# A change to a kernel

A Trainium2 kernel in raw Bass. Each change is traced through the code before it is run; then its result is given, and at the end why.

## The inputs

The reference program's inputs, by name, type and shape:

~~~text
x: float32 [3125, 64]
src: int32 [103125]
dst: int32 [103125]
edge_attr_64: float32 [103125, 64]
edge_attr_9: float32 [103125, 9]
L0_gnn_W_l: float32 [64, 64]
L0_gnn_b_l: float32 [64]
L0_gnn_W_r: float32 [64, 64]
L0_gnn_gamma: float32 [64]
L0_gnn_beta: float32 [64]
L1_gnn_W: float32 [64, 64]
L1_gnn_b: float32 [64]
L2_gnn_Wq: float32 [64, 128]
L2_gnn_Cqk: float32 [64, 9, 128]
L2_gnn_Cv: float32 [64, 9, 128]
L2_gnn_k_w1: float32 [64, 64]
L2_gnn_k_b1: float32 [64]
L2_gnn_k_w2: float32 [64, 128]
L2_gnn_k_b2: float32 [128]
L2_gnn_v_w1: float32 [64, 64]
L2_gnn_v_b1: float32 [64]
L2_gnn_v_w2: float32 [64, 128]
L2_gnn_v_b2: float32 [128]
L2_gnn_W_out: float32 [128, 64]
L2_gnn_W_self: float32 [64, 64]
L2_gnn_gamma: float32 [64]
L2_gnn_beta: float32 [64]
L3_gnn_W_msg: float32 [128, 64]
L3_gnn_b_msg: float32 [64]
L3_gnn_W_upd: float32 [128, 64]
L3_gnn_b_upd: float32 [64]
~~~

## The kernel

This version passes the check below. Parts that the changes do not touch are left out, as marked.

~~~python
from contextlib import ExitStack
import concourse.bass as bass
from concourse import mybir
F32 = mybir.dt.float32
F32R = mybir.dt.float32r
BF16 = mybir.dt.bfloat16
I32 = mybir.dt.int32
ALU = mybir.AluOpType
ACT = mybir.ActivationFunctionType
AX_X = mybir.AxisListType.X
P = 128
D = 64
N = 3125
E = 103125
TG = 4
GE = TG * P
G = 2 * (-(-E // (2 * GE)))
T = G * TG
EP = T * P
NB = 26
NP = NB * P
PADN = 3200
NC = 8
CW = NP // NC
# ... lines 25 to 33 left out
class Phase:
    sems = []
    def __init__(self, nc, ctx, name):
        self.nc, self.ctx, self.name = nc, ctx, name
    def sem(self, name):
        handle = self.nc.alloc_semaphore(f"{self.name}_{name}")
        self.sems.append(handle)
        return handle
    def sb(self, name, shape, dt=F32):
        return self.ctx.enter_context(self.nc.sbuf_tensor(f"{self.name}_{name}", shape, dt))
    def ps(self, name, shape):
        return self.ctx.enter_context(self.nc.psum_tensor(f"{self.name}_{name}", shape, F32))
def recycle(nc):
    nc.clear_and_free_semaphores(Phase.sems)
    Phase.sems.clear()
    nc.all_engine_barrier()
def setup(nc, dram, sb):
    with ExitStack() as ctx:
        ph = Phase(nc, ctx, "setup")
        loaded = ph.sem("loaded")
# ... lines 54 to 63 left out
        split = ph.sem("split")
        line_cur = ph.sb("line_cur", [P, T], I32)
        line_scaled = ph.sb("line_scaled", [P, T])
        before = ph.sb("before", [1, 1])
        dst_f = ph.sb("dst_f", [P, T])
# ... lines 69 to 74 stand in the diff
            (sb["src_i"][:, 0:T], dram["src_tab"]), (sb["dst_i"][:], dram["dst_tab"]),
            (line_cur[:], dram["dst_line"].rearrange("(p t) -> p t", p=P)),
            (sb["x_t"][:], dram["x_t"]),
        ]
        for name in ("L0_W_l", "L0_W_r", "L1_W", "L2_Wq", "L2_W_out", "L2_W_self"):
# ... lines 80 to 87 stand in the diff
        loads.append((sb["L2_w2"][D:2 * D, :], dram["L2_v_w2"]))
        loads.append((sb["L2_k_b2"][:], dram["L2_k_b2"].rearrange("(p a) -> p a", a=1)))
        loads.append((sb["L2_v_b2"][:], dram["L2_v_b2"].rearrange("(p a) -> p a", a=1)))
        for name in ("L2_Cqk", "L2_Cv"):
            loads.append((paths[name][:, 0:4, :], dram[name][0:4 * P, :].rearrange("(c p) o -> p c o", p=P)))
            loads.append((paths[name][0:D, 4, :], dram[name][4 * P:, :]))
            loads.append((paths[name][D:P, 4, :], dram[name][4 * P:, :]))
        loads.append((sb["L3_W_msg"][:, 0:D], dram["L3_W_msg"][0:D, :]))
        loads.append((sb["L3_W_msg"][:, D:2 * D], dram["L3_W_msg"][D:2 * D, :]))
        loads.append((sb["L3_b_msg"][:], dram["L3_b_msg"].partition_broadcast(P)))
        loads.append((sb["L3_W_upd_x"][:], dram["L3_W_upd"][0:D, :]))
# ... lines 99 to 110 stand in the diff
                      allow_small_or_imprecise_dtypes=True).then_inc(iota_done, 1)
            pool.iota(sb["iota_col"][:], [[0, 1]], base=0, channel_multiplier=1,
                      allow_small_or_imprecise_dtypes=True).then_inc(iota_done, 1)
# ... lines 114 to 131 left out
        def _(dve):
# ... lines 133 to 135 left out
            dve.wait_ge(loaded, 16 * len(loads))
            dve.tensor_copy(dst_f[:], sb["dst_i"][:]).then_inc(dst_float, 1)
            for k, name in enumerate(("L2_Cqk", "L2_Cv")):
# ... lines 139 to 144 stand in the diff
            dve.wait_ge(step, 3)
            dve.tensor_copy(sb["src_hi"][:], tmp_i[:]).then_inc(step, 1)
# ... lines 147 to 153 left out
            half = T // 2
            dve.memset(sb["src_i"][:, T:], 0).then_inc(tables_done, 1)
            for k in range(2):
                cols = slice(k * half, (k + 1) * half)
                dve.tensor_tensor(sb["dst_local"][:, cols], dst_f[:, cols], base_ps[:, k, 0:half],
                                  ALU.subtract).then_inc(tables_done, 1)
                dve.tensor_scalar(sb["node_of_part"][:, cols], base_ps[:, k, 0:half], sb["iota_col"][:, 0:1],
                                  DST_SCALE, ALU.add, ALU.mult).then_inc(tables_done, 1)
        @block.tensor
        def _(pe):
            pe.wait_ge(step, 2)
            pe.wait_ge(dst_float, 1)
            half = T // 2
            for k in range(2):
                mm = nc.tensor.matmul(base_ps[:, k, 0:half], first_row[:], dst_f[:, k * half:(k + 1) * half],
                                      start=True, stop=True)
            mm.then_inc(base_bcast, 1)
# ... lines 171 to 174 left out
def sum_loop(nc, name, dram_table, sb, acc, counts):
    M = D + 1 if counts else D
    with ExitStack() as ctx:
        ph = Phase(nc, ctx, name)
# ... lines 179 to 198 left out
        block = ctx.enter_context(nc.Block())
        @block.scalar
        def _(act):
            def stage(g, n, p, first):
                if not first:
                    act.wait_ge(rows_in[p], 64 * n)
                nc.scalar.copy(idx[p][:], sb["src_i"][:, bass.ds(TG * g, TG)]).then_inc(idx_ready[p], 1)
            for p in range(2):
                stage(p, 0, p, True)
            with act.Fori(1, G // 2) as n:
                for p in range(2):
                    stage(2 * n + p, n, p, False)
        @block.gpsimd
        def _(pool):
            pool.wait_ge(ones_set, 2)
            def gather(g, n, p, first):
                pool.wait_ge(idx_ready[p], n + 1)
                if not first:
                    pool.wait_ge(sums_ready, g - 1)
                pool.sem_inc(pool_go, 1)
                for t in range(TG):
                    pool.indirect_dma_start(
                        rows[p][:, t, 0:D], None, dram_table,
                        bass.IndirectOffsetOnAxis(ap=idx[p][:, t:t + 1], axis=0)).then_inc(rows_in[p], 16)
            for p in range(2):
                gather(p, 0, p, True)
            with pool.Fori(1, G // 2) as n:
                for p in range(2):
                    gather(2 * n + p, n, p, False)
# ... lines 228 to 276 left out
        def _(pe):
# ... lines 278 to 295 left out
            with pe.Fori(1, G // 2) as n:
# ... lines 297 to 301 left out
        if counts:
            @block.sync
            def _(sp):
                sp.wait_ge(hist_copied, 1)
                sp.dma_start(dram_deg_of(sb), sb["out_deg"][:]).then_inc(sb["deg_out_sem"], 16)
                sp.wait_ge(sb["deg_out_sem"], 16)
def dram_deg_of(sb):
    return sb["dram_out_deg"].rearrange("(a b) -> a b", a=NB)
def chunks(ps, rows=D):
# ... lines 311 to 316 stand in the diff
    for c in range(NC):
        for k, (w, x) in enumerate(terms):
# ... lines 319 to 321 left out
def count_reciprocals(nc, sb):
    with ExitStack() as ctx:
        ph = Phase(nc, ctx, "counts")
        spread, deg_in, clamped, rec_done, done = (ph.sem(n) for n in ("spread", "deg_in", "clamped", "rec_done", "done"))
        deg = ph.sb("deg", [P, NP])
        rec = ph.sb("rec", [P, NP])
        ps = ph.ps("ps", [P, NC, 512])
        block = ctx.enter_context(nc.Block())
        @block.sync
        def _(sp):
            sp.dma_start(deg[D:P, :], sb["dram_out_deg"].partition_broadcast(D)).then_inc(deg_in, 16)
        @block.tensor
        def _(pe):
            node_products(nc, ps, [(sb["cnt_spread"][:], sb["acc"][0:D + 1, :])]).then_inc(spread, 1)
        @block.vector
        def _(dve):
            dve.wait_ge(deg_in, 16)
            dve.tensor_scalar(deg[D:P, :], deg[D:P, :], 1.0, None, ALU.max).then_inc(clamped, 1)
            dve.wait_ge(spread, 1)
            dve.tensor_scalar(nodes(deg), chunks(ps), 1.0, None, ALU.max).then_inc(clamped, 1)
            dve.wait_ge(clamped, 2)
# ... lines 343 to 352 stand in the diff
                cols = slice(c * CW, (c + 1) * CW)
                act.wait_ge(rec_done, c + 1)
                nc.scalar.activation(sb["rsqrt_in"][:, cols], rec[0:D, cols], ACT.Sqrt).then_inc(done, 1)
                nc.scalar.activation(sb["rsqrt_out"][:, cols], rec[D:P, cols], ACT.Sqrt).then_inc(done, 1)
def node_linear(nc, name, sb, acc, factor, terms, bias, out, relu=False):
    with ExitStack() as ctx:
        ph = Phase(nc, ctx, name)
        scaled, summed, done = ph.sem("scaled"), ph.sem("summed"), ph.sem("done")
        agg = ph.sb("agg", [D, NP])
        ps = ph.ps("ps", [P, NC, 512])
        block = ctx.enter_context(nc.Block())
        @block.vector
        def _(dve):
            for c in range(NC):
                dve.tensor_tensor(part(agg, c), part(acc, c), part(factor, c), ALU.mult).then_inc(scaled, 1)
        @block.tensor
        def _(pe):
            for c in range(NC):
                pe.wait_ge(scaled, c + 1)
                for k, (w, x) in enumerate(terms):
                    mm = nc.tensor.matmul(ps[0:D, c, 0:CW], w, part(agg if x is None else x, c),
                                          start=(k == 0), stop=(k == len(terms) - 1))
                mm.then_inc(summed, 1)
        @block.scalar
        def _(act):
            for c in range(NC):
                act.wait_ge(summed, c + 1)
                nc.scalar.activation(part(out, c), ps[0:D, c, 0:CW], ACT.Relu if relu else ACT.Identity,
                                     bias=bias[:, 0:1]).then_inc(done, 1)
def batch_norm(nc, name, sb, h, gamma, beta, relu):
    with ExitStack() as ctx:
        ph = Phase(nc, ctx, name)
# ... lines 385 to 387 left out
        block = ctx.enter_context(nc.Block())
        total, mean, sqsum, var, std, rstd, scale = (col[:, i:i + 1] for i in range(7))
        @block.vector
        def _(dve):
# ... lines 392 to 395 left out
            dve.tensor_scalar(h[:], h[:], mean, None, ALU.subtract).then_inc(step, 1)
# ... lines 397 to 407 left out
        def _(act):
            act.wait_ge(var_done, 1)
            nc.scalar.activation(std, var, ACT.Sqrt).then_inc(std_done, 1)
            act.wait_ge(affine, 1)
            nc.scalar.activation(h[:], h[:], ACT.Relu if relu else ACT.Identity, bias=beta[:, 0:1],
                                 scale=scale).then_inc(std_done, 1)
def add_layer_norm(nc, name, sb, x, h):
    HALF = NC // 2
    with ExitStack() as ctx:
        ph = Phase(nc, ctx, name)
        sum_done, mean_done, centred, sq_done, var_done, std_done, rec_done, moved, done = (
            ph.sem(n) for n in ("sum_done", "mean_done", "centred", "sq_done", "var_done", "std_done", "rec_done",
# ... lines 420 to 422 left out
        rec = ph.sb("rec", [P, HALF, CW])
        rec_up = ph.sb("rec_up", [D, HALF, CW])
        ps = ph.ps("ps", [P, NC, 512])
        block = ctx.enter_context(nc.Block())
        order = [c for k in range(HALF) for c in (k, k + HALF)]
        @block.vector
        def _(dve):
            for c in order:
                dve.tensor_tensor(part(x, c), part(x, c), part(h, c), ALU.add).then_inc(sum_done, 1)
            for i, c in enumerate(order):
                dve.wait_ge(mean_done, i + 1)
                dve.tensor_tensor(part(x, c), part(x, c), ps[0:D, c, 0:CW], ALU.subtract).then_inc(centred, 1)
            for k in range(HALF):
                dve.wait_ge(std_done, k + 1)
                dve.reciprocal(rec[:, k, :], std[:, k, :]).then_inc(rec_done, 1)
                if k == HALF - 1:
                    dve.wait_ge(rec_done, HALF)
                    dve.tensor_tensor(part(x, k), part(x, k), rec[0:D, k, :], ALU.mult).then_inc(done, 1)
                    dve.wait_ge(moved, HALF)
                    dve.tensor_tensor(part(x, k + HALF), part(x, k + HALF), rec_up[:, k, :], ALU.mult).then_inc(done, 1)
        @block.gpsimd
        def _(pool):
            for k in range(HALF - 1):
                pool.wait_ge(rec_done, k + 1)
                pool.tensor_tensor(part(x, k), part(x, k), rec[0:D, k, :], ALU.mult).then_inc(done, 1)
                pool.wait_ge(moved, k + 1)
                pool.tensor_tensor(part(x, k + HALF), part(x, k + HALF), rec_up[:, k, :], ALU.mult).then_inc(done, 1)
        @block.tensor
        def _(pe):
            for i, c in enumerate(order):
                pe.wait_ge(sum_done, i + 1)
                nc.tensor.matmul(ps[0:D, c, 0:CW], sb["mean_mat"][:, D:2 * D], part(x, c), start=True, stop=True
                                 ).then_inc(mean_done, 1)
            for k in range(HALF):
                pe.wait_ge(sq_done, 2 * k + 2)
                nc.tensor.matmul(ps[:, k, 0:CW], sb["mean_mat"][:, D:3 * D], part(sq, k), start=True, stop=False)
                nc.tensor.matmul(ps[:, k, 0:CW], sb["mean_mat"][:, 0:2 * D], part(sq, k + HALF), start=False, stop=True
                                 ).then_inc(var_done, 1)
        @block.scalar
        def _(act):
            for i, c in enumerate(order):
                act.wait_ge(centred, i + 1)
                nc.scalar.activation(part(sq, c), part(x, c), ACT.Square).then_inc(sq_done, 1)
            for k in range(HALF + 1):
                if k < HALF:
                    act.wait_ge(var_done, k + 1)
                    nc.scalar.activation(std[:, k, :], ps[:, k, 0:CW], ACT.Sqrt, bias=sb["eps_col"][:, 0:1]
                                         ).then_inc(std_done, 1)
                if k >= 1:
                    act.wait_ge(rec_done, k)
                    nc.scalar.copy(rec_up[:, k - 1, :], rec[D:P, k - 1, :]).then_inc(moved, 1)
def write_rows(nc, name, sb, x, terms, width, outs, factor=None, bias=None):
    with ExitStack() as ctx:
        ph = Phase(nc, ctx, name)
# ... lines 477 to 480 left out
        block = ctx.enter_context(nc.Block())
# ... lines 482 to 501 left out
        def _(pe):
            pe.wait_ge(scaled, 1)
            for r, blocks in enumerate(rounds):
                if r >= 2:
                    pe.wait_ge(copied, r - 1)
                for b in blocks:
                    at = (b - blocks[0]) * width
                    for col, w in terms:
                        o = ps[:, r % 2, at + col:at + col + (D if w is None else w.shape[1])]
                        if w is None:
                            mm = nc.tensor.transpose(o, xs[:, b * P:(b + 1) * P], sb["ident"][0:D, 0:D])
                        else:
                            mm = nc.tensor.matmul(o, xs[:, b * P:(b + 1) * P], w, start=True, stop=True)
                mm.then_inc(made, 1)
        @block.sync
        def _(sp):
            sp.wait_ge(copied, len(rounds))
            n = 0
            for to, col, w in outs:
                full = to.shape[0] // P
                sp.dma_start(to[0:full * P, :].rearrange("(b p) f -> p b f", p=P),
                             rows[:, 0:full, col:col + w]).then_inc(out_sem, 16)
                n += 16
                if to.shape[0] % P:
                    sp.dma_start(to[full * P:, :], rows[0:to.shape[0] % P, full, col:col + w]).then_inc(out_sem, 16)
                    n += 16
            sp.wait_ge(out_sem, n)
def attention_loop(nc, dram, sb):
    with ExitStack() as ctx:
        ph = Phase(nc, ctx, "attn")
        two = range(2)
        idx_ready = [ph.sem(f"idx_ready{p}") for p in two]
        rows_in = [ph.sem(f"rows_in{p}") for p in two]
        feat_in = [ph.sem(f"feat_in{p}") for p in two]
# ... lines 536 to 538 left out
        xt_ps, hid_ps, q_ps, w_ps, k_ps, v_ps, vt_ps, attn_ps, sum_ps = (
            ph.sem(n) for n in ("xt_ps", "hid_ps", "q_ps", "w_ps", "k_ps", "v_ps", "vt_ps", "attn_ps", "sum_ps"))
        (pick_ready, z_ready, low_ready, ran, topped, shifted, onehot_ready, kw_ready, u_ready, vw_ready,
# ... lines 542 to 556 stand in the diff
        xt = [ph.sb(f"xt{p}", [P, GE]) for p in two]
        z = ph.sb("z", [P, 2, GE])
        z_hi = [ph.sb(f"z_hi{p}", [P, KC, GE], F32R) for p in two]
        z_lo = [ph.sb(f"z_lo{p}", [P, KC - 1, GE], F32R) for p in two]
        hid = [ph.sb(f"hid{p}", [P, GE]) for p in two]
        wk = ph.sb("wk", [P, GE])
        wv = ph.sb("wv", [P, GE])
        pick = ph.sb("pick", [P, TG, P])
        onehot = ph.sb("onehot", [P, TG, P])
        u = ph.sb("u", [P, GE])
        vw = [ph.sb(f"vw{p}", [P, GE]) for p in two]
        vx = ph.sb("vx", [P, GE])
        mask = [ph.sb(f"mask{p}", [P, GE + 1]) for p in two]
        run = [ph.sb(f"run{p}", [P, GE]) for p in two]
        top = ph.sb("top", [P, GE])
        ex = [ph.sb(f"ex{p}", [P, GE + 1]) for p in two]
# ... lines 573 to 577 left out
        b_xt, b_hid_vt, b_q, b_wk_sum, b_wv_den, b_k, b_v, b_attn = (
            ph.ps(n, [P, 512]) for n in ("b_xt", "b_hid_vt", "b_q", "b_wk_sum", "b_wv_den", "b_k", "b_v", "b_attn"))
        block = ctx.enter_context(nc.Block())
        def run_rounds(eng, prepare, body):
            prepare(0, 0, 0)
            body(0, 0, 0, True, True, False)
            body(1, 0, 1, True, True, True)
            body(2, 1, 0, True, True, True)
            body(3, 1, 1, True, True, True)
            with eng.Fori(2, G // 2 - 1) as n:
                for p in two:
                    body(2 * n + p, n, p, True, True, True)
            body(G - 2, G // 2 - 1, 0, True, True, True)
            body(G - 1, G // 2 - 1, 1, False, True, True)
            body(G, G // 2, 0, False, False, True)
        def after(g, n, p):
            return g + 1, n + p, 1 - p
        def is_first(g, k):
            return isinstance(g, int) and g == k
        @block.scalar
        def _(act):
            def stage_idx(g, p):
                nc.scalar.copy(idx[p][:], sb["src_i"][:, bass.ds(TG * g, TG)]).then_inc(idx_ready[p], 1)
            def prepare(g, n, p):
                act.wait_ge(xt_ps, g + 1)
                nc.scalar.copy(xt[p][:], b_xt[:]).then_inc(xt_sb, 1)
                stage_idx(g + 2, p)
                act.wait_ge(hid_ps, g + 1)
# ... lines 606 to 611 stand in the diff
            def body(g, n, p, next, front, back):
                q = 1 - p
                if next:
                    prepare(*after(g, n, p))
                if front:
                    act.wait_ge(w_ps, g + 1)
                    if not is_first(g, 0):
                        act.wait_ge(vw_ready, g)
                    nc.scalar.activation(wk[:], b_wk_sum[:], ACT.Identity, bias=sb["L2_k_b2"][:, 0:1]).then_inc(w_sb, 1)
                if next:
                    high(g + 1, q, 3)
                if front:
# ... lines 624 to 629 stand in the diff
                    nc.scalar.copy(et[:], b_wv_den[:].rearrange("p (t c) -> p t c", t=TG)).then_inc(vt_sb, 1)
                if front:
                    act.wait_ge(shifted, 2 * g + 2)
                    nc.scalar.activation(ex[p][:], ex[p][:], ACT.Exp).then_inc(ex_sb, 1)
                if back:
                    act.wait_ge(sum_ps, g)
                    if not (is_first(g, 1) or is_first(g, 2)):
                        act.wait_ge(added, STEPS * (g - 2))
# ... lines 638 to 644 stand in the diff
            stage_idx(1, 1)
            run_rounds(act, first, body)
        @block.gpsimd
        def _(pool):
# ... lines 649 to 657 left out
            def add(g, p):
                bases = window_bases(nc, mybir.EngineType.Pool, sb, TG * g)
                factor = ex[p][:, GE:GE + 1]
                steps = [(sb["acc"], bases[0], 1, factor, ALU.mult), (sb["den"], bases[0], 1, factor, ALU.mult)]
                for t in range(TG):
                    steps.append((sb["acc"], bases[t], P, sums[p][:, t, :], ALU.add))
                    steps.append((sb["den"], bases[t], P, dens[p][:, t, :], ALU.add))
                pool.wait_ge(sum_sb, 2 * (g + 1))
                for k, (acc, base, width, term, op) in enumerate(steps):
                    if k >= 2:
                        pool.wait_ge(added, STEPS * g + k - 1)
                    elif not is_first(g, 0):
# ... lines 670 to 675 left out
            def make_mask(g, n, p, first):
                pool.wait_ge(dst_in[p], 16 * (n + 1))
# ... lines 678 to 683 stand in the diff
                if not is_first(g, 0):
                    pool.wait_ge(vt_ps, g)
# ... lines 686 to 707 stand in the diff
            weigh(G - 2, 0)
            add(G - 3, 1)
            weigh(G - 1, 1)
            add(G - 2, 0)
            add(G - 1, 1)
        @block.sync
        def _(sp):
# ... lines 715 to 722 stand in the diff
                for k in two:
                    sp.dma_start(sh[p][k * D:(k + 1) * D, :, :], dram["edge_sh"][k::2, edges].partition_broadcast(D)
                                 ).then_inc(sh_in[p], 16)
                if not first:
                    sp.wait_ge(masked, g - 1)
                    sp.wait_ge(pick_ready, g - 1)
                sp.dma_start(dst[p][:], dram["dst_scaled"][bass.ds(g * GE, GE + 1)].partition_broadcast(P)
                             ).then_inc(dst_in[p], 16)
                if not first:
                    sp.wait_ge(q_ps, g - 1)
                for t in range(TG):
                    sp.dma_start(qwin[p][:, t, :], dram["q_rows"][bass.ds(bases[t], P), :]).then_inc(qwin_in[p], 16)
            for p in two:
                load(p, 0, p, True)
            with sp.Fori(1, G // 2) as n:
# ... lines 738 to 740 left out
        def _(pe):
            def prepare(g, n, p):
                pe.wait_ge(rows_in[p], 64 * (n + 1))
                if not is_first(g, 0):
                    pe.wait_ge(xt_sb, g)
# ... lines 746 to 755 stand in the diff
                for t in range(TG):
                    mm = nc.tensor.matmul(b_q[:, t * P:(t + 1) * P], qwin[p][:, t, :], pick[:, t, :],
# ... lines 758 to 771 left out
            def body(g, n, p, next, front, back):
                q = 1 - p
                if next:
                    prepare(*after(g, n, p))
                if front:
                    split_product(b_k, "L2_Cqk", g, p, True).then_inc(k_ps, 1)
                    pe.wait_ge(hid_sb, g + 1)
                    if is_first(g, 1):
                        pe.wait_ge(w_sb, 2)
                    elif back:
                        pe.wait_ge(sum_sb, 2 * (g - 1))
# ... lines 783 to 789 left out
                if back:
                    pe.wait_ge(vx_ready, g)
                    if front:
                        pe.wait_ge(w_sb, 2 * (g + 1))
                    else:
                        pe.wait_ge(sum_sb, 2 * (g - 1))
                    if next:
                        pe.wait_ge(hid_sb, g + 2)
# ... lines 798 to 808 left out
                if back:
                    pe.wait_ge(vt_sb, 2 * g)
# ... lines 811 to 821 left out
            run_rounds(pe, first, body)
        @block.vector
        def _(dve):
            dve.memset(run[1][:], LOWEST).then_inc(dve_set, 1)
            dve.memset(mask[0][:, GE:GE + 1], 0.0).then_inc(dve_set, 1)
            dve.memset(mask[1][:, GE:GE + 1], 0.0).then_inc(dve_set, 1)
            dve.memset(zero[:], 0.0).then_inc(dve_set, 1)
            def backward(t, n):
                a = t[:]
                return bass.AP(a.tensor, a.offset + n - 1, [list(a.ap[0]), [-1, GE]])
            def make_pick(g, n, p):
                dve.wait_ge(dst_in[p], 16 * (n + 1))
                if not is_first(g, 0):
                    dve.wait_ge(q_ps, g)
                dve.tensor_tensor(pick[:], dst[p][:, 1:GE + 1].rearrange("p (t e) -> p t e", t=TG),
                                  sb["node_of_part"][:, bass.ds(TG * g, TG)].unsqueeze(2).to_broadcast([P, TG, P]),
                                  ALU.is_equal).then_inc(pick_ready, 1)
            def make(g, n, p, c):
                if c == 0:
                    dve.wait_ge(sh_in[p], 32 * (n + 1))
                    dve.wait_ge(xt_sb, g + 1)
                if c >= 2:
                    dve.wait_ge(low_ready, KC * g + c - 1)
                elif not is_first(g, 0):
                    dve.wait_ge(low_ready, KC * g)
                dve.tensor_tensor(z[:, c % 2, :], xt[p][:], sh[p][:, c, :], ALU.mult).then_inc(z_ready, 1)
            def low(g, n, p, c):
                dve.wait_ge(high_sb, KC * g + c + 1)
                if c < KC - 1:
                    dve.tensor_tensor(z_lo[p][:, c, :], z[:, c % 2, :], z_hi[p][:, c, :].bitcast(F32),
                                      ALU.subtract).then_inc(low_ready, 1)
                else:
                    dve.tensor_tensor(z_hi[p][D:P, c, :], z[D:P, c % 2, :], z_hi[p][D:P, c, :].bitcast(F32),
                                      ALU.subtract).then_inc(low_ready, 1)
# ... lines 856 to 867 left out
            def maxima(g, n, p):
                q = 1 - p
                dve.wait_ge(attn_ps, g + 1)
                dve.wait_ge(masked, g + 1)
                dve.tensor_tensor_scan(run[p][:], mask[p][:, 0:GE], b_attn[:], run[q][:, GE - 1:GE],
                                       ALU.add, ALU.max).then_inc(ran, 1)
                dve.wait_ge(ran, g + 1)
                dve.tensor_tensor_scan(backward(top, GE), backward(mask[p], GE + 1), backward(run[p], GE), LOWEST,
                                       ALU.add, ALU.max).then_inc(topped, 1)
                dve.wait_ge(topped, g + 1)
                if not (is_first(g, 0) or is_first(g, 1)):
                    dve.wait_ge(added, STEPS * (g - 1))
                dve.tensor_tensor(ex[p][:, 0:GE], b_attn[:], top[:], ALU.subtract).then_inc(shifted, 1)
                dve.scalar_tensor_tensor(out=ex[p][:, GE:GE + 1], in0=run[q][:, GE - 1:GE], scalar=top[:, 0:1],
                                         in1=zero[:], op0=ALU.subtract, op1=ALU.min).then_inc(shifted, 1)
            def body(g, n, p, next, front, back):
                if next:
                    make_pick(*after(g, n, p))
                if back:
                    if not is_first(g, 1):
                        dve.wait_ge(sum_ps, g - 1)
                    dve.tensor_tensor(onehot[:], sb["iota_row"][:].unsqueeze(1).to_broadcast([P, TG, P]),
                                      sb["dst_local"][:, bass.ds(TG * g - TG, TG)].unsqueeze(2).to_broadcast([P, TG, P]),
                                      ALU.is_equal).then_inc(onehot_ready, 1)
                if next:
                    split_begin(*after(g, n, p))
                if front:
                    dve.wait_ge(k_ps, g + 1)
                    dve.wait_ge(w_sb, 2 * g + 1)
                    dve.tensor_tensor(u[:], b_k[:], wk[:], ALU.mult).then_inc(kw_ready, 1)
# ... lines 898 to 900 left out
                if next:
                    split_end(*after(g, n, p))
                if front:
                    dve.wait_ge(v_ps, g + 1)
                    dve.wait_ge(w_sb, 2 * g + 2)
                    dve.tensor_tensor(vw[p][:], b_v[:], wv[:], ALU.mult).then_inc(vw_ready, 1)
                if front:
                    maxima(g, n, p)
            def first(g, n, p):
                make_pick(g, n, p)
                split_begin(g, n, p)
                split_end(g, n, p)
            dve.wait_ge(dve_set, 4)
            run_rounds(dve, first, body)
def attention_out(nc, sb, h):
    with ExitStack() as ctx:
        ph = Phase(nc, ctx, "attn_out")
        shifted, inverted, scaled, summed, done = (ph.sem(n) for n in ("shifted", "inverted", "scaled", "summed", "done"))
        rec = ph.sb("rec", [P, NP])
        ps = ph.ps("ps", [P, NC, 512])
        block = ctx.enter_context(nc.Block())
# ... lines 922 to 924 left out
        def _(dve):
            for c in range(NC):
                dve.tensor_scalar(cols(sb["den"], c), cols(sb["den"], c), 1e-16, None, ALU.add).then_inc(shifted, 1)
            for c in range(NC):
                dve.wait_ge(shifted, c + 1)
                dve.reciprocal(cols(rec, c), cols(sb["den"], c)).then_inc(inverted, 1)
        @block.gpsimd
        def _(pool):
            for c in range(NC):
                pool.wait_ge(inverted, c + 1)
                pool.tensor_tensor(cols(sb["acc"], c), cols(sb["acc"], c), cols(rec, c), ALU.mult).then_inc(scaled, 1)
        @block.tensor
        def _(pe):
            for c in range(NC):
                nc.tensor.matmul(ps[0:D, c, 0:CW], sb["L2_W_self"][:], part(sb["x_t"], c), start=True, stop=False)
                pe.wait_ge(scaled, c + 1)
                nc.tensor.matmul(ps[0:D, c, 0:CW], sb["L2_W_out"][:], cols(sb["acc"], c), start=False, stop=True
                                 ).then_inc(summed, 1)
        @block.scalar
        def _(act):
            for c in range(NC):
                act.wait_ge(summed, c + 1)
                nc.scalar.copy(part(h, c), ps[0:D, c, 0:CW]).then_inc(done, 1)
def message_loop(nc, dram, sb):
    with ExitStack() as ctx:
        ph = Phase(nc, ctx, "msg")
        two = range(2)
# ... lines 952 to 968 left out
        block = ctx.enter_context(nc.Block())
        def is_first(g, k):
            return isinstance(g, int) and g == k
# ... lines 972 to 980 left out
        def _(act):
            def stage(g, p):
                nc.scalar.copy(idx[p][:], sb["src_i"][:, bass.ds(TG * g, TG)]).then_inc(idx_ready[p], 1)
# ... lines 984 to 1000 left out
        def _(pool):
            def gather(g, n, p, first):
                pool.wait_ge(idx_ready[p], n + 1)
                if not first:
                    pool.wait_ge(pre_ready, g - 1)
                pool.sem_inc(pool_go, 1)
                for t in range(TG):
                    pool.indirect_dma_start(
                        rows[p][:, t, :], None, dram["a_rows"],
                        bass.IndirectOffsetOnAxis(ap=idx[p][:, t:t + 1], axis=0)).then_inc(rows_in[p], 16)
            for p in two:
                gather(p, 0, p, True)
            with pool.Fori(1, G // 2) as n:
                for p in two:
                    gather(2 * n + p, n, p, False)
        @block.sync
        def _(sp):
            def load(g, p, first):
                if not first:
                    sp.wait_ge(pick_ready, g - 1)
                sp.dma_start(dst[p][:].rearrange("p t e -> p (t e)"),
                             dram["dst_scaled"][bass.ds(g * GE + 1, GE)].partition_broadcast(P)).then_inc(dst_in[p], 16)
                if not first:
                    sp.wait_ge(picked, g - 1)
                bases = window_bases(nc, mybir.EngineType.SP, sb, TG * g)
                for t in range(TG):
                    sp.dma_start(bwin[p][:, t, :], dram["b_rows"][bass.ds(bases[t], P), :]).then_inc(bwin_in[p], 16)
# ... lines 1028 to 1100 left out
def program(nc, dram, out):
    Phase.sems.clear()
    with ExitStack() as ctx:
        sb = {}
        def table(name, shape, dt=F32):
            sb[name] = ctx.enter_context(nc.sbuf_tensor(name, shape, dt))
        table("src_i", [P, T + 2 * TG], I32)
        table("dst_i", [P, T], I32)
        for name in ("dst_local", "node_of_part"):
            table(name, [P, T])
        table("iota_row", [P, P])
        table("iota_col", [P, 1])
        table("ident", [P, P])
        table("mean_mat", [D, 3 * D])
        table("eps_col", [P, 1])
        table("cnt_spread", [D + 1, D])
        table("head_sum", [HD, HD])
        for name in ("L0_W_l", "L0_W_r", "L1_W", "L2_W_self", "L3_W_upd_x", "L3_W_upd_a"):
            table(name, [D, D])
        table("L2_W_out", [HD, D])
# ... lines 1121 to 1127 stand in the diff
        table("L2_v_b2", [HD, 1])
        for name in ("L2_Cqk_hi", "L2_Cqk_lo", "L2_Cv_hi", "L2_Cv_lo"):
            table(name, [P, KC, HD], F32R)
        table("L3_W_msg", [D, 2 * D])
        table("L3_b_msg", [P, D])
# ... lines 1133 to 1144 stand in the diff
        scratch("a_rows", (NP, D))
        scratch("b_rows", (NP, D))
        sb["dram_out_deg"] = dram["out_deg_line"]
        with ExitStack() as early:
            for name in ("src_hi", "src_lo"):
# ... lines 1150 to 1156 stand in the diff
            node_linear(nc, "lin0", sb, sb["acc"], sb["rec_in"],
                        [(sb["L0_W_l"][:], None), (sb["L0_W_r"][:], sb["x_t"])], sb["L0_b_l"], sb["h"])
            batch_norm(nc, "bn0", sb, sb["h"], sb["L0_gamma"], sb["L0_beta"], True)
            add_layer_norm(nc, "ln0", sb, sb["x_t"], sb["h"])
            write_rows(nc, "rows1", sb, sb["x_t"], [(0, None)], D, [(dram["x1_rows"], 0, D)], factor=sb["rsqrt_out"])
# ... lines 1162 to 1167 stand in the diff
        attention_loop(nc, dram, sb)
        sb["h"] = ctx.enter_context(nc.sbuf_tensor("h_late", [D, NP], F32))
# ... lines 1170 to 1175 stand in the diff
        node_linear(nc, "lin3", sb, sb["acc"], sb["rec_in"],
                    [(sb["L3_W_upd_x"][:], sb["x_t"]), (sb["L3_W_upd_a"][:], None)], sb["L3_b_upd"], sb["h"], relu=True)
        add_layer_norm(nc, "ln3", sb, sb["x_t"], sb["h"])
        write_rows(nc, "rows4", sb, sb["x_t"], [(0, None)], D, [(out, 0, D)])
def kernel(**inputs):
# ... lines 1181 to 1188 left out
    arrays = {
        "x": np.concatenate([a["x"], np.zeros((NP - N, D), a["x"].dtype)]),
        "x_t": np.concatenate([a["x"].T, np.zeros((D, NP - N), a["x"].dtype)], axis=1),
# ... lines 1192 to 1194 left out
        "edge_feat": np.concatenate([a["edge_attr_64"].T, np.zeros((D, pad), a["edge_attr_64"].dtype)], axis=1),
# ... lines 1196 to 1205 left out
    dram = {k: nc.dram_tensor("in_" + k, v.shape, mybir.dt.from_np(v.dtype), kind="ExternalInput").ap()
            for k, v in arrays.items()}
# ... lines 1208 to 1211 left out
~~~

## The check

Each version is built for the chip and then run in the instruction-level simulator with its race detector on. The run must end, and the outputs must be finite and agree with the reference within bounds. A version can fail by a data race, a semaphore race, a deadlock, NaN or inf, wrong values, a read of memory that it has not written, or a refusal by the build. The simulator fills memory that was never written with NaN and refuses most reads of bytes that still belong to an earlier tile.

## Change 1, to the kernel above

~~~diff
--- before.py
+++ after.py
@@ -69,6 +69,7 @@
         first_row = ph.sb("first_row", [P, P])
         tmp_i = ph.sb("tmp_i", [P, T], I32)
         base_ps = ph.ps("base_ps", [P, 2, 512])
+        w1 = ph.sb("w1", [P, 2 * D])
         paths = {name: ph.sb(name, [P, KC, HD]) for name in ("L2_Cqk", "L2_Cv")}
         block = ctx.enter_context(nc.Block())
         loads = [
@@ -80,8 +81,10 @@
             loads.append((sb[name][:], dram[name]))
         for name in ("L0_b_l", "L0_gamma", "L0_beta", "L1_b", "L2_gamma", "L2_beta", "L3_b_upd"):
             loads.append((sb[name][:], dram[name].rearrange("(p a) -> p a", a=1)))
-        loads.append((sb["L2_w1"][:, 0:D], dram["L2_k_w1"]))
-        loads.append((sb["L2_w1"][:, D:2 * D], dram["L2_v_w1"]))
+        for k in range(2):
+            half = slice(k * D, (k + 1) * D)
+            loads.append((w1[half, 0:D], dram["L2_k_w1"]))
+            loads.append((w1[half, D:2 * D], dram["L2_v_w1"]))
         loads.append((sb["L2_b1"][0:D, :], dram["L2_k_b1"].rearrange("(p a) -> p a", a=1)))
         loads.append((sb["L2_b1"][D:2 * D, :], dram["L2_v_b1"].rearrange("(p a) -> p a", a=1)))
         loads.append((sb["L2_w2"][0:D, :], dram["L2_k_w2"]))
@@ -99,12 +102,16 @@
         loads.append((sb["L3_W_upd_a"][:], dram["L3_W_upd"][D:2 * D, :]))
         @block.sync
         def _(sp):
-            for to, frm in loads:
+            for to, frm in loads[0::2]:
                 sp.dma_start(to, frm).then_inc(loaded, 16)
             sp.wait_ge(scaled_done, 2)
             sp.dma_start(dram["dst_scaled"][1:1 + EP].rearrange("(p t) -> p t", p=P), line_scaled[:]).then_inc(scaled_out, 16)
             sp.dma_start(dram["dst_scaled"][0:1].rearrange("(p t) -> p t", p=1), before[:]).then_inc(scaled_out, 16)
             sp.wait_ge(scaled_out, 32)
+        @block.scalar
+        def _(act):
+            for to, frm in loads[1::2]:
+                act.dma_start(to, frm).then_inc(loaded, 16)
         @block.gpsimd
         def _(pool):
             pool.iota(sb["iota_row"][:], [[1, P]], base=0, channel_multiplier=0,
@@ -139,6 +146,9 @@
                 dve.tensor_copy(sb[name + "_hi"][:], paths[name][:]).then_inc(split, 1)
                 dve.wait_ge(split, k + 1)
                 dve.tensor_tensor(sb[name + "_lo"][:], paths[name][:], sb[name + "_hi"][:].bitcast(F32), ALU.subtract)
+            dve.tensor_copy(sb["L2_w1_hi"][:], w1[:]).then_inc(split, 1)
+            dve.wait_ge(split, 3)
+            dve.tensor_tensor(sb["L2_w1_lo"][:], w1[0:D, :], sb["L2_w1_hi"][0:D, :].bitcast(F32), ALU.subtract)
             dve.tensor_scalar(line_scaled[:], line_cur[:], DST_SCALE, None, ALU.mult).then_inc(scaled_done, 1)
             dve.memset(before[:], -DST_SCALE).then_inc(scaled_done, 1)
             dve.tensor_scalar(tmp_i[:], sb["src_i"][:, 0:T], 7, None, ALU.logical_shift_right).then_inc(step, 1)
@@ -311,6 +321,14 @@
     return ps[0:rows, :, 0:CW]
 def nodes(t, rows=D):
     return t[0:rows, :].rearrange("p (c w) -> p c w", c=NC)
+def move(nc, name, to, frm):
+    with ExitStack() as ctx:
+        moved = Phase(nc, ctx, name).sem("moved")
+        block = ctx.enter_context(nc.Block())
+        @block.sync
+        def _(sp):
+            sp.dma_start(to, frm).then_inc(moved, 16)
+            sp.wait_ge(moved, 16)
 def part(t, c):
     return t[0:D, c * CW:(c + 1) * CW]
 def node_products(nc, ps, terms, rows=D):
@@ -343,10 +361,8 @@
             for c in range(NC):
                 cols = slice(c * CW, (c + 1) * CW)
                 dve.reciprocal(rec[:, cols], deg[:, cols]).then_inc(rec_done, 1)
-        @block.gpsimd
-        def _(pool):
-            pool.wait_ge(rec_done, NC)
-            pool.tensor_copy(sb["rec_in"][:], rec[0:D, :]).then_inc(done, 1)
+            dve.wait_ge(rec_done, NC)
+            dve.tensor_copy(sb["rec_in"][:], rec[0:D, :]).then_inc(done, 1)
         @block.scalar
         def _(act):
             for c in range(NC):
@@ -542,15 +558,17 @@
          dve_set) = (
             ph.sem(n) for n in ("pick_ready", "z_ready", "low_ready", "ran", "topped", "shifted", "onehot_ready",
                                 "kw_ready", "u_ready", "vw_ready", "dve_set"))
-        xt_sb, hid_sb, w_sb, ex_sb, vt_sb, sum_sb, high_sb = (
-            ph.sem(n) for n in ("xt_sb", "hid_sb", "w_sb", "ex_sb", "vt_sb", "sum_sb", "high_sb"))
-        masked, vx_ready = ph.sem("masked"), ph.sem("vx_ready")
+        xt_sb, hid_sb, w_sb, ex_sb, vt_sb, sum_sb, high_sb, feat_high_sb = (
+            ph.sem(n) for n in ("xt_sb", "hid_sb", "w_sb", "ex_sb", "vt_sb", "sum_sb", "high_sb",
+                                "feat_high_sb"))
+        masked, vx_ready, feat_low_ready = ph.sem("masked"), ph.sem("vx_ready"), ph.sem("feat_low_ready")
         added, acc_clear = ph.sem("added"), ph.sem("acc_clear")
         STEPS = 2 + 2 * TG
         pool_go, pe_go = ph.sem("pool_go"), ph.sem("pe_go")
         idx = [ph.sb(f"idx{p}", [P, TG], I32) for p in two]
         rows = [ph.sb(f"rows{p}", [P, TG, 2 * D]) for p in two]
-        feat = [ph.sb(f"feat{p}", [D, GE]) for p in two]
+        feat = [ph.sb(f"feat{p}", [P, GE]) for p in two]
+        feat_split = ph.sb("feat_split", [P, GE], F32R)
         sh = [ph.sb(f"sh{p}", [P, KC, GE]) for p in two]
         dst = [ph.sb(f"dst{p}", [P, GE + 1]) for p in two]
         qwin = [ph.sb(f"qwin{p}", [P, TG, HD]) for p in two]
@@ -606,6 +624,11 @@
                 nc.scalar.activation(hid[p][:], b_hid_vt[:], ACT.Relu, bias=sb["L2_b1"][:, 0:1]).then_inc(hid_sb, 1)
                 for c in range(3):
                     high(g, p, c)
+            def feat_high(g, n, p):
+                act.wait_ge(feat_in[p], 32 * (n + 1))
+                if not is_first(g, 0):
+                    act.wait_ge(hid_ps, g)
+                nc.scalar.copy(feat_split[:], feat[p][:]).then_inc(feat_high_sb, 1)
             def high(g, p, c):
                 act.wait_ge(z_ready, KC * g + c + 1)
                 nc.scalar.copy(z_hi[p][:, c, :], z[:, c % 2, :]).then_inc(high_sb, 1)
@@ -624,6 +647,8 @@
                     nc.scalar.activation(wv[:], b_wv_den[:], ACT.Identity, bias=sb["L2_v_b2"][:, 0:1]).then_inc(w_sb, 1)
                 if next:
                     high(g + 1, q, 4)
+                    if not is_first(g, G - 2):
+                        feat_high(g + 2, n + 1, p)
                 if back:
                     act.wait_ge(vt_ps, g)
                     nc.scalar.copy(vt[:], b_hid_vt[:].rearrange("p (t c) -> p t c", t=TG)).then_inc(vt_sb, 1)
@@ -638,7 +663,9 @@
                     nc.scalar.copy(sums[q][:], b_wk_sum[:].rearrange("p (t c) -> p t c", t=TG)).then_inc(sum_sb, 1)
                     nc.scalar.copy(dens[q][:], b_wv_den[:].rearrange("p (t c) -> p t c", t=TG)).then_inc(sum_sb, 1)
             def first(g, n, p):
+                feat_high(g, n, p)
                 prepare(g, n, p)
+                feat_high(*after(g, n, p))
                 high(g, p, 3)
                 high(g, p, 4)
             stage_idx(0, 0)
@@ -678,6 +705,10 @@
                 if not first:
                     pool.wait_ge(topped, g - 1)
                 pool.tensor_tensor(mask[p][:, 0:GE], dst[p][:, 0:GE], dst[p][:, 1:GE + 1], ALU.subtract).then_inc(masked, 1)
+            def feat_low(g, p):
+                pool.wait_ge(feat_high_sb, g + 1)
+                pool.tensor_tensor(feat_split[D:P, :], feat[p][D:P, :], feat_split[D:P, :].bitcast(F32),
+                                   ALU.subtract).then_inc(feat_low_ready, 1)
             def weigh(g, p):
                 pool.wait_ge(ex_sb, g + 1)
                 pool.wait_ge(vw_ready, g + 1)
@@ -686,22 +717,28 @@
                 pool.tensor_tensor(vx[:], ex[p][:, 0:GE], vw[p][:], ALU.mult).then_inc(vx_ready, 1)
             for p in two:
                 gather(p, 0, p, True)
+            feat_low(0, 0)
             make_mask(0, 0, 0, True)
+            feat_low(1, 1)
             pool.wait_ge(acc_clear, 2)
             gather(2, 1, 0, False)
             make_mask(1, 0, 1, True)
+            feat_low(2, 0)
             weigh(0, 0)
             gather(3, 1, 1, False)
             make_mask(2, 1, 0, False)
+            feat_low(3, 1)
             weigh(1, 1)
             add(0, 0)
             with pool.Fori(2, G // 2) as n:
                 gather(2 * n, n, 0, False)
                 make_mask(2 * n - 1, n - 1, 1, False)
+                feat_low(2 * n, 0)
                 weigh(2 * n - 2, 0)
                 add(2 * n - 3, 1)
                 gather(2 * n + 1, n, 1, False)
                 make_mask(2 * n, n, 0, False)
+                feat_low(2 * n + 1, 1)
                 weigh(2 * n - 1, 1)
                 add(2 * n - 2, 0)
             make_mask(G - 1, G // 2 - 1, 1, False)
@@ -715,8 +752,9 @@
             def load(g, n, p, first):
                 edges = bass.ds(g * GE, GE)
                 if not first:
-                    sp.wait_ge(hid_ps, g - 1)
-                sp.dma_start(feat[p][:], dram["edge_feat"][:, edges]).then_inc(feat_in[p], 16)
+                    sp.wait_ge(feat_low_ready, g - 1)
+                for k in two:
+                    sp.dma_start(feat[p][k * D:(k + 1) * D, :], dram["edge_feat"][:, edges]).then_inc(feat_in[p], 16)
                 bases = window_bases(nc, mybir.EngineType.SP, sb, TG * g)
                 if not first:
                     sp.wait_ge(z_ready, KC * (g - 1))
@@ -746,10 +784,12 @@
                 for t in range(TG):
                     mm = nc.tensor.transpose(b_xt[:, t * P:(t + 1) * P], rows[p][:, t, :], sb["ident"][:])
                 mm.then_inc(xt_ps, 1)
-                pe.wait_ge(feat_in[p], 16 * (n + 1))
+                pe.wait_ge(feat_low_ready, g + 1)
                 if is_first(g, 1) or is_first(g, 2):
                     pe.wait_ge(hid_sb, g)
-                nc.tensor.matmul(b_hid_vt[:], sb["L2_w1"][:], feat[p][:], start=True, stop=True).then_inc(hid_ps, 1)
+                nc.tensor.matmul(b_hid_vt[:], sb["L2_w1_hi"][:], feat_split[:], start=True, stop=False)
+                nc.tensor.matmul(b_hid_vt[:], sb["L2_w1_lo"][:], feat_split[0:D, :], start=False, stop=True
+                                 ).then_inc(hid_ps, 1)
             def pick_q(g, n, p):
                 pe.wait_ge(qwin_in[p], 64 * (n + 1))
                 pe.wait_ge(pick_ready, g + 1)
@@ -1121,7 +1161,8 @@
         table("L2_Wq", [D, HD])
         for name in ("L0_b_l", "L0_gamma", "L0_beta", "L1_b", "L2_gamma", "L2_beta", "L3_b_upd"):
             table(name, [D, 1])
-        table("L2_w1", [D, 2 * D])
+        table("L2_w1_hi", [P, 2 * D], F32R)
+        table("L2_w1_lo", [D, 2 * D], F32R)
         table("L2_b1", [2 * D, 1])
         table("L2_w2", [2 * D, HD])
         table("L2_k_b2", [HD, 1])
@@ -1133,12 +1174,12 @@
         table("x_t", [D, NP])
         table("acc", [P, NP])
         table("den", [HD, NP])
-        table("rec_in", [D, NP])
         sb["deg_out_sem"] = ctx.enter_context(nc.semaphore("deg_out"))
         def scratch(name, shape):
             dram[name] = nc.dram_tensor(name, shape, F32, kind="Internal").ap()
         scratch("dst_scaled", (EP + 1,))
         scratch("out_deg_line", (NP,))
+        scratch("rec_in_kept", (D, NP))
         scratch("x1_rows", (NP, D))
         scratch("x_twice", (NP, 2 * D))
         scratch("q_rows", (NP, HD))
@@ -1150,7 +1191,7 @@
                 sb[name] = early.enter_context(nc.sbuf_tensor(name, [P, T], F32))
             sb["out_deg"] = early.enter_context(nc.sbuf_tensor("out_deg", [NB, P], F32))
             setup(nc, dram, sb)
-            for name in ("h", "rsqrt_in", "rsqrt_out"):
+            for name in ("h", "rsqrt_in", "rsqrt_out", "rec_in"):
                 sb[name] = early.enter_context(nc.sbuf_tensor(name, [D, NP], F32))
             sum_loop(nc, "sum0", dram["x"], sb, sb["acc"], True)
             count_reciprocals(nc, sb)
@@ -1162,6 +1203,7 @@
             sum_loop(nc, "sum1", dram["x1_rows"], sb, sb["acc"], False)
             node_linear(nc, "lin1", sb, sb["acc"], sb["rsqrt_in"], [(sb["L1_W"][:], None)], sb["L1_b"], sb["h"])
             add_layer_norm(nc, "ln1", sb, sb["x_t"], sb["h"])
+            move(nc, "rec_out", dram["rec_in_kept"], sb["rec_in"][:])
         write_rows(nc, "rows2", sb, sb["x_t"], [(0, None), (D, None), (2 * D, sb["L2_Wq"][:])], 4 * D,
                    [(dram["x_twice"], 0, 2 * D), (dram["q_rows"], 2 * D, HD)])
         recycle(nc)
@@ -1170,6 +1212,8 @@
         attention_out(nc, sb, sb["h"])
         batch_norm(nc, "bn2", sb, sb["h"], sb["L2_gamma"], sb["L2_beta"], False)
         add_layer_norm(nc, "ln2", sb, sb["x_t"], sb["h"])
+        sb["rec_in"] = ctx.enter_context(nc.sbuf_tensor("rec_in_late", [D, NP], F32))
+        move(nc, "rec_back", sb["rec_in"][:], dram["rec_in_kept"])
         write_rows(nc, "rows3", sb, sb["x_t"], [(0, sb["L3_W_msg"][:])], 2 * D,
                    [(dram["a_rows"], 0, D), (dram["b_rows"], D, D)], bias=sb["L3_b_msg"])
         message_loop(nc, dram, sb)
~~~

### Trace

1. Hunks in order.
- Setup gains `w1` [P, 2D]. Four loads fill it, replacing two loads into `L2_w1`.
- `loads` is split: even entries on SP, odd on a new scalar block, all incrementing `loaded`.
- DVE writes `L2_w1_hi` and `L2_w1_lo`, and `split` reaches 3.
- `move` is a new DMA helper with its own semaphore.
- In `count_reciprocals` the `rec_in` copy goes from Pool to DVE.
- The attention loop adds `feat_high_sb`, `feat_low_ready` and `feat_split` [P, GE] F32R. `feat` grows to P partitions.
- ACT gains `feat_high` and Pool gains `feat_low`. SP loads `feat` twice. PE does two matmuls into `b_hid_vt`.
- `L2_w1` becomes hi/lo tables.
- `rec_in` leaves the tables, lives in `early`, goes to DRAM `rec_in_kept`, and returns as `rec_in_late`.

2. Setup loads. Can the split queue let DVE start early? DVE waits `16 * len(loads)`, the whole sum of both halves. The Trainium skill's DMA page warns that a shared semaphore's intermediate value says nothing about which DMA landed; only the full total is used in the printed wait, so every load has landed. The destinations are disjoint: `w1[half, 0:D]` and `w1[half, D:2*D]` for halves 0:64 and 64:128 cover all of `w1`. Lines 114 to 131 are left out; any other wait on `loaded` there is not visible.

3. The `split` count. The loop k=0,1 brings it to 1 and 2. The copy to `L2_w1_hi` brings 3, and `dve.wait_ge(split, 3)` precedes the subtraction that reads `L2_w1_hi[0:D]`. Every operand starts at partition 0 and lies in SBUF. The lo table carries no increment, but its reader is phases later, beyond the setup block. The inner `half = T // 2` is local to the DVE and PE functions, so the new slice named `half` does not disturb it.

4. Arithmetic of the new product. `L2_w1_hi` holds hi(w1) in both row halves. `feat_split` holds hi(feat) in rows 0:64 and feat − hi(feat) in rows 64:128. The first matmul, K=128, gives hi·hi + hi·lo. The second, K=64, adds lo·hi with `start=False, stop=True`. Only the lo·lo term is dropped. Both write the same 128 by 512 fp32 outputs, exactly one bank, and both operands of each are F32R. The first clears the bits and the second accumulates in the same region with no other matmul between them.

5. `feat_split` ordering. Who may overwrite it while it is read? ACT's `feat_high(g)` waits `hid_ps >= g`, which the second matmul of group g−1 increments; PE matmuls complete in order, so both reads are over. That matmul followed `feat_low_ready >= g`, so Pool's in-place write of g−1 is past too. Pool's `feat_low(g)` waits `feat_high_sb >= g+1`. PE waits `feat_low_ready >= g+1`, which carries ACT's write of rows 0:64 through Pool.

6. `feat` reload. Load 2 into `feat[0]` waits `feat_low_ready >= 1`. Pool's read of group 0 is done, and it followed ACT's read. The two DMAs add 32 per load, and ACT waits `32 * (n + 1)`: 32 for group 0, 64 for group 2. No two loads of one slot overlap in flight, because the earlier one was consumed first. The largest value is 32·101 = 3232.

7. Indices of `feat_high`. G = 2·ceil(103125/1024) = 202. `first` does groups 0 and 1, since `after(0,0,0)` is (1, 0, 1). body(0) does (2, 1, 0), body(1) does (3, 1, 1), and loop trip n=2 does 6 and 7 after bodies 2 and 3 did 4 and 5. The last trip, n=99, reaches g=199 and does 201. body(200) is an int equal to G−2 and skips. body(201) has `next` False. Total 0..201. Pool does 0, 1, 2, 3, then 2n and 2n+1 for n=2..100, also ending at 201. The counts match.

8. Deadlock at the start. ACT runs `stage_idx(0,0)`, `stage_idx(1,1)`, `feat_high(0)`, then waits `xt_ps` and `hid_ps` 1. Pool issues two gathers and `feat_low(0)`, so PE reaches hid 0. ACT then runs `feat_high(1)`. Pool passes `make_mask(0)`, which needs only a dst load, and runs `feat_low(1)`, so PE prepare(1) in body(0) proceeds. ACT body(0) does `feat_high(2)` after `w_ps` 1 and before its Exp. Pool needs it before `weigh(0,0)`, and `weigh` needs the later Exp: same direction. SP's load 2 needs only `feat_low_ready` 1 for its features. `feat_low(3)` comes after `weigh(0,0)` and `make_mask(2)`, which needs `topped` 1 from DVE body(0). ACT reaches `feat_high(3)` in body(1) through hid 2, already fed by `feat_low(2)`.

9. Middle trip, n=50. Pool `feat_low(100)` follows `make_mask(99)`, which needs `topped` 98, from DVE body(97). It also needs ACT body(98) up to `feat_high`. ACT body(98) needs hid 99, hence `feat_low(99)`, from Pool's previous trip. PE consumes `feat_low(100)` in body(99). Before it on Pool stand `weigh(97)` (ACT body 97, `vt_ps` 97) and `add(96)` (`sum_sb` 194, ACT body 97). For the odd half, `feat_low(101)` follows `weigh(98)`, `add(97)` (`sum_sb` 196, ACT body 98) and `make_mask(100)` (`topped` 99, DVE body 98); PE asks for it only in body(100). SP load 100 waits `feat_low_ready` 99, and the waits of load 99 before it ask for `masked` and `q_ps` 98. Every edge points to an earlier round. The printed part shows no cycle. The tail adds no waits beyond group 201.

10. Bank `b_hid_vt`. Could the second matmul meet ACT reading the bank? ACT's relu waits `hid_ps`, posted by the second. At reuse, `wait_ge(vt_sb, 2 * g)` in the earlier body, with the `hid_sb` waits for groups 1 and 2, stands ahead of both matmuls. ACT's `feat_high` now sits before the vt copy, but waits only for features and an already met `hid_ps`.

11. Pool operands: `feat`, `feat_split` bitcast, output F32R, all SBUF on partitions 64:128. GpSimd touches no PSUM. Element-wise in-place access on its own partitions has the same pattern on both sides.

12. `rec_in`. DVE now waits `rec_done` 8 before copying `rec[0:D]`; ACT's Sqrt only reads `rec`. The tensor is allocated in `early` before the counts phase, and lin0 reads it there. `rec_out` runs before `early` closes and waits `moved` 16, so the DRAM copy has landed before the bytes are reused. `rec_back` fills all 64 × 3328 values and waits 16. lin3 then looks up `sb["rec_in"]`, the late tensor. The old name is not read in between in the printed code.

13. Space. Attention loses 13312 bytes per partition and gains 2048 + 512; `feat` already reserved every partition. Setup gains small tables and loses `rec_in`. Message phase totals gain about 512. Semaphores grow by only a few.

14. Weighing. No fault follows from the printed lines. The riskiest new access is ACT's rewrite of the single-buffered `feat_split` against PE and Pool, closed by `act.wait_ge(hid_ps, g)` together with `pe.wait_ge(feat_low_ready, g + 1)`. Residual doubt lies in the unseen setup lines and the builder's view of F32R written by Pool. The forecast is a pass.

Verdict before the run: it passes the check (chance of passing: 84 in 100).

### Result

The version failed with a data race.

~~~text
RaceCondition: Serialization hazard (Pool instruction with Q7 core 4 reading SBUF partitions 64-79 then Pool instruction with Q7 core 0 reading SBUF partitions 64-79): the earlier instruction completes at semaphore $103 >= 64 and engine Pool has only waited for $103 >= 0 when the current instruction issues; two Q7 cores both reading, or both writing, the same 16 SBUF partitions at the same time can corrupt data and hang the Pool engine (seen on trn2 hardware). Make the Pool engine wait for the earlier instruction's completion before it issues the current one.
Earlier instruction:
I-2192 :  PL DMACopy out=[dt.float32@attn_rows0_set+384:[[512, 128], [1, 128]]] in=[dt.float32@x_twice_set:[[128, 3328], [1, 128]], dt.int32@attn_idx0_set+3:[[4, 128], [1, 1]], R[Pool_last_index_2190]] queue=qPoolDynamic mode=Copy oob_is_err=True cce_op=AluOpType.bypass single_packet=False ant_dge_precooked=False  update:S[attn_rows_in0]+=16
Current instruction:
I-2208 :  PL TensorTensor wait:S[attn_feat_high_sb]>=1 out=[dt.float32r@attn_feat_split_set+32768:[[512, 64], [1, 512]]] in=[dt.float32@attn_feat0_set+32768:[[512, 64], [1, 512]], dt.float32@attn_feat_split_set+32768:[[512, 64], [1, 512]]] op=AluOpType.subtract  update:S[attn_feat_low_ready]++1
~~~

## Trying a fix

The message pairs two Pool instructions. I-2192 is the fourth gather of slot 0: it reads `attn_idx0` with core 4 on partitions 64-79 and completes at `rows_in0` 64 (4 x 16). I-2208 is `feat_low(0, 0)`: offset 32768 is 64 rows of 512, so its operands start at partition 64 and core 0 takes 64-79. Its wait on `feat_high_sb` orders it after ACT, not after the gather. Change 1 set this off with `feat[p][D:P, :]` in `feat_low`. Every gather, `make_mask`, `weigh` and `add` around it starts at partition 0, so waiting for this gather alone leaves the same slip before and after each call. The cure tried here is to start `feat_low` at partition 0. The low half then lies in rows 0:64, so the second matmul must reach the high half in rows 64:128, with `L2_w1_lo` there too.

~~~diff
--- before.py
+++ after.py
@@ -149,5 +149,5 @@
             dve.tensor_copy(sb["L2_w1_hi"][:], w1[:]).then_inc(split, 1)
             dve.wait_ge(split, 3)
-            dve.tensor_tensor(sb["L2_w1_lo"][:], w1[0:D, :], sb["L2_w1_hi"][0:D, :].bitcast(F32), ALU.subtract)
+            dve.tensor_tensor(sb["L2_w1_lo"][:], w1[:], sb["L2_w1_hi"][:].bitcast(F32), ALU.subtract)
             dve.tensor_scalar(line_scaled[:], line_cur[:], DST_SCALE, None, ALU.mult).then_inc(scaled_done, 1)
             dve.memset(before[:], -DST_SCALE).then_inc(scaled_done, 1)
@@ -708,5 +708,5 @@
             def feat_low(g, p):
                 pool.wait_ge(feat_high_sb, g + 1)
-                pool.tensor_tensor(feat_split[D:P, :], feat[p][D:P, :], feat_split[D:P, :].bitcast(F32),
+                pool.tensor_tensor(feat_split[0:D, :], feat[p][0:D, :], feat_split[0:D, :].bitcast(F32),
                                    ALU.subtract).then_inc(feat_low_ready, 1)
             def weigh(g, p):
@@ -789,5 +789,5 @@
                     pe.wait_ge(hid_sb, g)
                 nc.tensor.matmul(b_hid_vt[:], sb["L2_w1_hi"][:], feat_split[:], start=True, stop=False)
-                nc.tensor.matmul(b_hid_vt[:], sb["L2_w1_lo"][:], feat_split[0:D, :], start=False, stop=True
+                nc.tensor.matmul(b_hid_vt[:], sb["L2_w1_lo"][:], feat_split[:], start=False, stop=True
                                  ).then_inc(hid_ps, 1)
             def pick_q(g, n, p):
@@ -1163,5 +1163,5 @@
             table(name, [D, 1])
         table("L2_w1_hi", [P, 2 * D], F32R)
-        table("L2_w1_lo", [D, 2 * D], F32R)
+        table("L2_w1_lo", [P, 2 * D], F32R)
         table("L2_b1", [2 * D, 1])
         table("L2_w2", [2 * D, HD])
~~~

With `feat_low` on partitions 0:64, cores 0 to 3 serve the same partitions as in the neighbouring Pool instructions. Both matmuls now have K=128 and start at partition 0; the second gives lo·lo + lo·hi, so the product is complete. The wider table keeps its bytes per partition, and no semaphore or count changes. What remains is a fault that the first one hid, in the waits or the float32r operands; the printed waits show none. Chance of passing: 88 in 100.

The patched version passed the check.

The pass confirms that starting `feat_low` at partition 0 closes the reported hazard and that nothing else fails the check; the patched version was not run on a chip. It cures the fault: each core keeps its partitions, Pool keeps the subtraction, and no wait is added. It gives up no overlap and now includes lo·lo. "Every gather" and "`add`" rest partly on left-out lines. No other printed place needs mending.

## Why change 1 failed

The deciding rule comes from the message: two Q7 cores must not both read, or both write, the same 16 partitions at once. The GPSIMD page of the Trainium skill adds that consecutive Pool instructions are no barrier between cores. Before the change, `make_mask` also followed gathers unwaited, but its operands start at partition 0, so each core met only its own partitions.

A chip can be harmed: the message says that this can corrupt data and hang the Pool engine, as seen on trn2.

The trace in hindsight. Step 11 stopped short at "Element-wise in-place access on its own partitions has the same pattern on both sides." That holds for the one instruction, but the step did not ask which cores serve partitions 64:128 when the operands start at 64, and never compared the instruction with its Pool neighbours. The printed code showed the difference: `mask[p][:, 0:GE]` and `vx[:]` start at partition 0, while `feat[p][D:P, :]` starts at 64.

Step 8 passed the spot, "Pool issues two gathers and `feat_low(0)`", as a question of progress only, and did not count `idx` as something Pool's cores could still be reading. Step 5 ordered `feat_split` among ACT, Pool and PE, which is not where the message lies. Step 14 placed the main risk there, and its "No fault follows from the printed lines" and its forecast of a pass were wrong.

To carry over. When a change puts a Pool compute instruction among Pool instructions that start at another partition, indirect DMAs included, work out which Q7 core serves each 16-partition group in both. Where different cores both read, or both write, one group, look for a Pool wait on the earlier one's completion, or start both at the same partition.
